# A change to a kernel

A Trainium2 kernel in raw Bass. Each change is traced through the code before it is run; then its result is given, and at the end why.

## The inputs

From the reference program:

~~~python
kernel_name = 'mk_decoder_postln_d1_seqx_r4_e786a2'
~~~

The reference program's inputs, by name, type and shape:

~~~text
x: float32 [16, 256, 256]
ctx_1024: float32 [16, 256, 256]
L0_attn_qkv_w: float32 [768, 256]
L0_attn_qkv_b: float32 [768]
L0_attn_proj_w: float32 [256, 256]
L0_attn_proj_b: float32 [256]
L0_xattn_Wq: float32 [256, 256]
L0_xattn_bq: float32 [256]
L0_xattn_Wk: float32 [256, 256]
L0_xattn_bk: float32 [256]
L0_xattn_Wv: float32 [256, 256]
L0_xattn_bv: float32 [256]
L0_ffn_gate_w: float32 [16, 256]
L0_ffn_w_gate_up: float32 [16, 256, 256]
L0_ffn_w_down: float32 [16, 128, 256]
L0_ffn_shared_w_gate: float32 [704, 256]
L0_ffn_shared_w_up: float32 [704, 256]
L0_ffn_shared_w_down: float32 [256, 704]
L0_ffn_shared_gate_w: float32 [1, 256]
~~~

## The kernel

This version passes the check below. Parts that the changes do not touch are left out, as marked.

~~~python
from contextlib import ExitStack
import numpy as np
import concourse.bass as bass
from concourse import mybir
P = 128
ALU = mybir.AluOpType
ACT = mybir.ActivationFunctionType
AX = mybir.AxisListType
F32 = mybir.dt.float32
F32R = mybir.dt.float32r
I32 = mybir.dt.int32
NB = 16
N = 256
D = 256
H = 16
HD = D // H
TT = N // P
KC = D // P
TILES = NB * TT
# ... lines 20 to 27 stand in the diff
NR = E + 2
BLOCKS = 2 * NB * N // P + E - 1
CLEAR = -(-BLOCKS // NB)
LOG_P = P.bit_length() - 1
FF = 704
FC = -(-FF // P)
FF_PAD = FC * P
class Step:
    def __init__(self, turn, c, unroll=2):
        self.turn, self.c, self.unroll, self.static = turn, c, unroll, isinstance(turn, int)
        self.n = unroll * turn + c
        self.par = c % 2
    def __add__(self, k):
        return Step(self.turn, self.c + k, self.unroll)
    def __sub__(self, k):
        return Step(self.turn, self.c - k, self.unroll)
    def least(self, k):
        return not self.static or self.n >= k
    def inside(self):
        return not self.static or 0 <= self.n < NB
class Pipeline:
    def __init__(self, first, loop0, loop1, last, users, count=NB):
        self.first, self.loop0, self.loop1, self.last, self.users, self.count = first, loop0, loop1, last, users, count
        self.bank = {name: bank for name, bank, _ in users}
    def use(self, step, name):
        mine = [u for u in self.users if u[1] == self.bank[name]]
        at = [u[0] for u in mine].index(name) + 1
        upto = step.n if step.static else self.loop0
        before = sum(0 <= i + u[2] < self.count for i in range(self.first, upto) for u in mine)
        if step.static:
            return before + sum(0 <= step.n + u[2] < self.count for u in mine[:at])
        return 2 * len(mine) * step.turn + (before + (step.c - self.loop0) * len(mine) + at)
    def steps(self, eng, body, shorter=0):
# ... lines 61 to 69 stand in the diff
    todo = [(c, l, r) for c in range(chunks) for l, r in ((0, 0), (1, 0), (0, 1))]
    for n, (c, l, r) in enumerate(todo):
        last = pe.matmul(out, lhs(l, c), rhs(r, c), start=(n == 0), stop=(n == len(todo) - 1))
    return last
# ... lines 74 to 82 stand in the diff
        def sem(name):
            return ctx.enter_context(nc.semaphore(name))
# ... lines 85 to 91 stand in the diff
        x_hl = sb("x_hl", [2, KC, N], F32R)
        t1 = sb("t1", [TT, 2 * D])
# ... lines 94 to 103 stand in the diff
        o_sb = [sb(f"o_sb{p}", [GROUPS, N]) for p in range(2)]
        w_raw = sb("w_raw", [KC, 3 * D])
        no_rows = sb("no_rows", [D])
        def psum(name):
            return ctx.enter_context(nc.psum_tensor(name, [P, 512], F32))
        ps_s = [psum(f"ps_s{p}") for p in range(2)]
        ps_t = [psum(f"ps_t{p}") for p in range(2)]
        ps_o = [psum(f"ps_o{p}") for p in range(2)]
        ps_g = [psum(f"ps_g{p}") for p in range(2)]
        weights_in = sem("weights_in")
        tables_in = sem("tables_in")
        rows_zero = sem("rows_zero")
        rows_cleared = sem("rows_cleared")
# ... lines 117 to 126 stand in the diff
        x_lo = sem("x_lo")
        full = [sem(f"full{g}") for g in range(2)]
        read = [sem(f"read{g}") for g in range(2)]
        rope_b = sem("rope_b")
# ... lines 131 to 140 stand in the diff
        t_full = sem("t_full")
        exp_done = sem("exp_done")
        pv_done = sem("pv_done")
# ... lines 144 to 150 stand in the diff
        @block.sync
        def _(sp):
            sp.dma_start(w_raw[:], a["qkvT"].rearrange("(c p) n -> p c n", p=P)).then_inc(weights_in, 16)
            sp.dma_start(xT[0][:], xT_dram[:, :, 0:N]).then_inc(xT_in[0], 16)
            for tile, src in ((cos_t[:], a["cos"].rearrange("(t p) q d -> p t q d", p=P)),
                              (sin_t[:], a["sin"].rearrange("(t p) q d -> p t q d", p=P)),
# ... lines 157 to 249 stand in the diff
                pe.wait_ge(max_done, H * b.n + HALF * (c + 1))
                for q in range(TT):
                    last = pe.transpose(ps_g[BANK[name]][:, q * P:(q + 1) * P], neg_m[c][:, q, :], ident[:, :])
                last.then_inc(full[BANK[name]], 1)
            def qk(i, tile, b):
                name = f"QK{tile}"
                fill(i, name)
                if tile == 0:
                    pe.wait_ge(x_hi, b.n + 1)
                    pe.wait_ge(x_lo, b.n + 1)
                product(pe, ps_g[BANK[name]][:, :], lambda l, c: x_hl[:, l, c, tile * P:(tile + 1) * P],
# ... lines 261 to 338 stand in the diff
                    if n == 0 and t.inside():
                        maxima_out(i, "MT1", 1, t)
                    if n == 1 and x.inside():
# ... lines 342 to 395 stand in the diff
            def lo_of(i, name, hl, hi_done, b):
                dve.wait_ge(hi_done, b.n + 1)
                bank = fetch(i, name)
                dve.tensor_tensor(hl[:, 1], bank.rearrange("p (c t) -> p c t", c=KC), hl[:, 0].bitcast(F32),
# ... lines 400 to 467 stand in the diff
    pipe = Pipeline(0, 2, 16, NB + 1, [("AT", 0, 0), ("LG", 6, -2), ("S2", 1, -1), ("PJ", 2, 0), ("P2T", 3, -1),
                                       ("XK", 4, 0), ("PV2", 5, -1), ("X1T", 0, 0), ("XV", 7, 0), ("XQ", 2, 0),
                                       ("X2T", 3, -1)])
    bank, use = pipe.bank, pipe.use
    with ExitStack() as ctx:
        def sb(name, shape, dt=F32):
            return ctx.enter_context(nc.sbuf_tensor(name, [P] + shape, dt))
        def sem(name):
            return ctx.enter_context(nc.semaphore(name))
# ... lines 477 to 481 left out
        w_raw = sb("x_w_raw", [4 * KC * D + KC * P])
# ... lines 483 to 487 left out
        heads = [sb(f"heads{p}", [TT, HD + 1, HD]) for p in range(2)]
# ... lines 489 to 492 left out
        rec = sb("rec", [TT, HD])
# ... lines 494 to 516 left out
        weights_hi = sem("x_weights_hi")
        weights_lo = sem("x_weights_lo")
        consts = sem("consts")
        met_dve = sem("c_met_dve")
        met_pool = sem("c_met_pool")
# ... lines 522 to 525 left out
        read = [sem(f"x_read{g}") for g in range(8)]
# ... lines 527 to 548 left out
        staged, at = [], 0
# ... lines 550 to 562 left out
        def _(sp):
            for name, dst, raw in staged:
                sp.dma_start(raw, a[name].rearrange("(c p) n -> p c n", p=P)).then_inc(weights_in, 16)
            for tile, src in ((pj_b[:], spread("proj_b")), (xv_b[:], spread("bv")), (xq_b[:], a["bq2"]), (xk_b[:], a["bk2"])):
                sp.dma_start(tile, src).then_inc(tables_in, 16)
            def load(b):
# ... lines 569 to 572 left out
                for t in range(TT):
                    sp.dma_start(heads[b.par][:, t], one(heads_in_dram, b, "o r d w -> r (o d) w")[t * P:(t + 1) * P, 0:HD + 1]
                                 ).then_inc(heads_in[b.par], 16)
                sp.dma_start(cT[b.par][:], cT_dram[:, :, bass.ds(b.n * N, N)]).then_inc(cT_in[b.par], 16)
                sp.dma_start(xr[b.par][:], one(x_dram, b, "o p t d -> p (o t) d")).then_inc(xr_in[b.par], 16)
            def step(i):
# ... lines 579 to 583 left out
                if b.inside():
                    sp.wait_ge(x2_done, TT * b.n + TT)
                    sp.dma_start(x2_all[:, bass.ds(b.n * TT, TT), :], x2[:]).then_inc(x2_out, 16)
                    sp.wait_ge(read[bank["X2T"]], use(i, "X2T"))
                    for part in range(2):
                        sp.dma_start(x2T_hl[part].rearrange("(c p) t -> p c t", p=P)[:, :, bass.ds(b.n * N, N)],
                                     x2_hl[:, part].bitcast(F32)).then_inc(x2T_out, 16)
            pipe.steps(sp, step, 2)
            sp.wait_ge(x2_out, 16 * NB)
            sp.wait_ge(x2T_out, 32 * NB)
        @block.tensor
        def _(pe):
            def fill(i, name):
                before = use(i, name) - 1
                if not isinstance(before, int) or before > 0:
                    pe.wait_ge(read[bank[name]], before)
                return ps[bank[name]]
            def turn(i, name, out, src):
# ... lines 602 to 609 left out
            def part(m, q):
                return slice(q * P, (q + 1) * P)
            pe.wait_ge(weights_lo, len(staged))
            def step(i):
# ... lines 614 to 623 left out
                if s.inside():
                    out = fill(i, "PJ")
                    pe.wait_ge(read[bank["AT"]], use(i, "AT"))
                    halves(i, "PJ", out, D, lambda l, c, q: att_hl[:, l, c, q * P:(q + 1) * P], lambda r, c: w_pj[:, r, c, :])
                if b.inside():
                    out = fill(i, "P2T")
                    pe.wait_ge(read[bank["S2"]], use(i, "S2"))
# ... lines 631 to 636 left out
                if b.inside():
                    out = fill(i, "PV2")
                    pe.wait_ge(read[bank["XV"]], use(i - 1, "XV"))
                    pe.wait_ge(read[bank["P2T"]], use(i, "P2T"))
# ... lines 641 to 651 left out
                if r.inside():
                    out = fill(i, "LG")
                    pe.wait_ge(read[bank["X2T"]], use(i - 1, "X2T"))
                    halves(i, "LG", out, P, lambda l, c, q: x2_hl[:, l, c, q * P:(q + 1) * P], lambda r, c: w_rt[:, r, c, :])
                if s.inside():
                    out = fill(i, "XQ")
                    pe.wait_ge(read[bank["X1T"]], use(i, "X1T"))
# ... lines 659 to 665 left out
        def _(act):
            act.wait_ge(weights_in, 16 * len(staged))
            for _, dst, raw in staged:
                act.copy(dst[:, 0], raw).then_inc(weights_hi, 1)
            act.wait_ge(consts, 2)
            def fetch(i, name):
                act.wait_ge(full[bank[name]], use(i, name))
                return ps[bank[name]]
            def hi_of(i, name, dst, done):
                act.copy(dst[:, 0], fetch(i, name).rearrange("p (c t) -> p c t", c=KC)).then_inc(done, 1)
            def context_hi(b):
                act.wait_ge(cT_in[b.par], 16 * (b.turn + b.c // 2 + 1))
                act.copy(c_hl[:, 0], cT[b.par][:]).then_inc(c_hi, 1)
            def step(i):
                s, b = i, i - 1
                if s.inside():
                    if s.least(1):
                        act.wait_ge(full[bank["XV"]], use(i - 1, "XV"))
                    context_hi(s)
                    if s.least(1):
                        act.wait_ge(full[bank["PJ"]], use(i - 1, "PJ"))
                    hi_of(i, "AT", att_hl, att_hi)
                if b.inside():
                    act.wait_ge(max2_done, b.n + 1)
                    if b.least(1):
                        act.wait_ge(full[bank["P2T"]], use(i - 1, "P2T"))
# ... lines 692 to 696 left out
                    last.then_inc(read[bank["S2"]], 1)
                    if b.least(1):
                        act.wait_ge(full[bank["PV2"]], use(i - 1, "PV2"))
# ... lines 700 to 848 left out
def routing(nc, a, logits, w_gu, w_dn, w_sgu, w_sdn, pos, block_expert, w_top, w_shared):
    RAWS = 2
    BY_POOL = 10
    with ExitStack() as ctx:
        def sb(name, shape, dt=F32):
            return ctx.enter_context(nc.sbuf_tensor(name, [P] + shape, dt))
        def sem(name):
            return ctx.enter_context(nc.semaphore(name))
# ... lines 857 to 867 left out
        both = sb("both", [TILES, E])
        upto = [sb(f"upto{p}", [TILES, E]) for p in range(2)]
        rows = sb("rows", [TILES, E])
# ... lines 871 to 873 left out
        before = sb("before", [BLOCKS, E])
# ... lines 875 to 1030 left out
def feed_forward(nc, a, x2_all, x2T_hl, w_gu, w_dn, w_sgu, w_sdn, pos, block_expert, w_top, w_shared, xs, ys, out, ident):
# ... lines 1032 to 1038 left out
    with ExitStack() as ctx:
        def sb(name, shape, dt=F32):
            return ctx.enter_context(nc.sbuf_tensor(name, [P] + shape, dt))
        def sem(name):
            return ctx.enter_context(nc.semaphore(name))
# ... lines 1044 to 1046 left out
        rows = [sb(f"rows{p}", [2, D]) for p in range(RING4)]
# ... lines 1048 to 1098 left out
        met_pool = sem("h_met_pool")
        xT_dram = x2T_hl.rearrange("q (c p) t -> p q c t", p=P)
# ... lines 1101 to 1105 left out
        def expert_steps(eng, body, ahead=0, before=None):
# ... lines 1107 to 1163 left out
        def _(pe):
# ... lines 1165 to 1206 left out
            def step(k):
# ... lines 1208 to 1215 left out
                if b.least(0) and there(b):
# ... lines 1217 to 1220 left out
                    product(pe, ps_gu[b.c % 2][:, 0:D], lambda l, c: xeT_hl[b.c % 2][:, l, c, :],
                            lambda r, c: w_gu[:, bass.ds(e, 1), r, c, :].rearrange("p o n -> p (o n)")).then_inc(gu_full, 1)
# ... lines 1223 to 1229 left out
                if b.least(0) and there(b):
# ... lines 1231 to 1234 left out
                    product(pe, ps_ye[b.c % 2][:, 0:D], lambda l, c: heT_hl[b.c % 2][:, l, :],
                            lambda r, c: w_dn[:, bass.ds(e, 1), r, :].rearrange("p o n -> p (o n)"), 1).then_inc(ye_full, 1)
# ... lines 1237 to 1242 left out
        def _(act):
            def chunk(j, c):
# ... lines 1245 to 1252 left out
                act.copy(hid_hl[c % 2][:, 0], hid[c % 2][:]).then_inc(hid_hi, 1)
# ... lines 1254 to 1259 left out
            def step(k):
                if there(k):
# ... lines 1262 to 1264 left out
                    act.copy(xeT_hl[k.c % 2][:, 0], ps_xeT[k.c % 2][:, 0:D].rearrange("p (c t) -> p c t", c=KC)).then_inc(xeT_hi, 1)
# ... lines 1266 to 1272 left out
                if b.least(0) and there(b):
# ... lines 1274 to 1276 left out
                    act.copy(heT_hl[b.c % 2][:, 0], ps_heT[b.c % 2][:, 0:P]).then_inc(heT_hi, 1)
# ... lines 1278 to 1281 left out
        def _(dve):
            def chunk(j, c):
# ... lines 1284 to 1286 left out
                dve.tensor_tensor(hid[c % 2][:], hid[c % 2][:], ps_up[c % 2][:, :], ALU.mult).then_inc(hid_done, 1)
                dve.wait_ge(hid_hi, n + 1)
                dve.tensor_tensor(hid_hl[c % 2][:, 1], hid[c % 2][:], hid_hl[c % 2][:, 0].bitcast(F32), ALU.subtract).then_inc(hid_lo, 1)
            def outputs(j, g):
                dve.wait_ge(y_full, 2 * j + g + 1)
                dve.wait_ge(row_copied, GT * (2 * j + g + 1))
                for q in range(GT):
                    t = GT * (2 * j + g) + q
                    dve.scalar_tensor_tensor(out=tile(t), in0=ps_y[q][:, 0:D],
                                             scalar=w_shared[:, bass.ds(t, 1)], in1=tile(t), op0=ALU.mult,
                                             op1=ALU.add).then_inc(y_read, 1)
            def combine(j, c):
# ... lines 1299 to 1301 left out
                dve.scalar_tensor_tensor(out=v, in0=moved[c % RING4][:, 0], scalar=w_top[:, 0, bass.ds(t, 1)], in1=v, op0=ALU.mult,
                                         op1=ALU.add).then_inc(added, 1)
                dve.wait_ge(added, t + 1)
                dve.scalar_tensor_tensor(out=v, in0=moved[c % RING4][:, 1], scalar=w_top[:, 1, bass.ds(t, 1)], in1=v, op0=ALU.mult,
                                         op1=ALU.add).then_inc(summed, 1)
# ... lines 1307 to 1312 left out
            def norm(j, c):
# ... lines 1314 to 1316 left out
                dve.tensor_scalar(tile(t), tile(t), mv[c % 2][:, 0:1], rstd[c % 2][:], ALU.subtract, ALU.mult).then_inc(normed, 1)
# ... lines 1318 to 1338 left out
            def step(k):
                if there(k):
                    dve.wait_ge(xeT_hi, k.n + 1)
                    dve.tensor_tensor(xeT_hl[k.c % 2][:, 1], ps_xeT[k.c % 2][:, 0:D].rearrange("p (c t) -> p c t", c=KC),
                                      xeT_hl[k.c % 2][:, 0].bitcast(F32), ALU.subtract).then_inc(xeT_lo, 1)
                b = k - 1
                if b.least(0) and there(b):
                    dve.wait_ge(he_silu, b.n + 1)
                    dve.tensor_tensor(he[b.c % 2][:], he[b.c % 2][:], ps_gu[b.c % 2][:, P:2 * P], ALU.mult).then_inc(he_done, 1)
                b = k - 2
                if b.least(0) and there(b):
                    dve.wait_ge(heT_hi, b.n + 1)
                    dve.tensor_tensor(heT_hl[b.c % 2][:, 1], ps_heT[b.c % 2][:, 0:P], heT_hl[b.c % 2][:, 0].bitcast(F32),
                                      ALU.subtract).then_inc(heT_lo, 1)
# ... lines 1353 to 1362 left out
        def _(pool):
            pool.memset(minus_half[:], -0.5).then_inc(half_set, 1)
            pool.wait_ge(half_set, 1)
            def scatter(j, c):
# ... lines 1367 to 1370 left out
                pool.tensor_copy(where[c][:], pos[:, :, bass.ds(t, 1)].rearrange("p k o -> p (k o)")).then_inc(where_set, 1)
# ... lines 1372 to 1385 left out
            def gather(j, c):
                t = RING4 * j + c
                if not isinstance(j, int):
                    pool.wait_ge(summed, t - RING4 + 1)
                apart(pool, met_pool)
                pool.tensor_copy(where[c][:], pos[:, :, bass.ds(t, 1)].rearrange("p k o -> p (k o)")).then_inc(where_set, 1)
                pool.wait_ge(where_set, TILES + t + 1)
                apart(pool, met_pool)
                for k in range(2):
                    pool.indirect_dma_start(out=moved[c][:, k], out_offset=None, in_=ys,
                                            in_offset=bass.IndirectOffsetOnAxis(ap=where[c][:, k:k + 1], axis=0)
                                            ).then_inc(gathered[c], 16)
            def root(j, c):
                t = RING4 * j + c
                pool.wait_ge(mv_done, t + 1)
                apart(pool, met_pool)
                pool.tensor_scalar(var_e[c % 2][:], mv[c % 2][:, 1:2], EPS, None, ALU.add).then_inc(var_done, 1)
# ... lines 1403 to 1406 left out
            with pool.Fori(0, TILES // RING4 - 1) as j:
                for c in range(RING4):
                    root(j, c)
                    gather(j + 1, c)
            for c in range(RING4):
                root(TILES // RING4 - 1, c)
# ... lines 1413 to 1419 stand in the diff
    ys = dram("expert_outputs", (BLOCKS * P, D))
    with ExitStack() as ctx:
        def sb(name, shape, dt=F32):
            return ctx.enter_context(nc.sbuf_tensor(name, [P] + shape, dt))
        ident = sb("ident", [P])
        self_attention(nc, a, heads, stacks, ident, xs)
# ... lines 1426 to 1438 left out
def host_arrays(v):
    f = {k: np.ascontiguousarray(x) for k, x in v.items()}
    out = {
        "x": f["x"],
        "xT": np.ascontiguousarray(f["x"].reshape(NB * N, D).T),
        "ctxT": np.ascontiguousarray(f["ctx_1024"].reshape(NB * N, D).T),
        "qkvT": np.ascontiguousarray(f["L0_attn_qkv_w"].T),
        "qkv_b": f["L0_attn_qkv_b"],
        "projT": np.ascontiguousarray(f["L0_attn_proj_w"].T.reshape(HD, HD, D).transpose(1, 0, 2).reshape(D, D)),
# ... lines 1448 to 1486 left out
~~~

## The check

Each version is built for the chip and then run in the instruction-level simulator with its race detector on. The run must end, and the outputs must be finite and agree with the reference within bounds. A version can fail by a data race, a semaphore race, a deadlock, NaN or inf, wrong values, a read of memory that it has not written, or a refusal by the build. The simulator fills memory that was never written with NaN and refuses most reads of bytes that still belong to an earlier tile. The race detector takes semaphore waits and drains, with what follows from them, as order. Queue order serves between TensorE's matmuls and transposes, except in the row-tile case below; on another engine it does not order a compute instruction's write after an earlier compute instruction's read, whatever the distance. It also counts as data races, when nothing orders them, two engines on one PSUM bank and 32-partition quadrant, reads included; two matmuls from different row tiles of one tiling mode into one bank and quadrant; and two Pool instructions in which different Q7 cores both read or both write the same 16 partitions, the cores being counted from each operand's start partition. A wait on an engine's compute instruction covers its earlier compute instructions. Most reads of SBUF or PSUM bytes last written under another tensor's name are refused, padding included.

## Change 1, to the kernel above

~~~diff
--- before.py
+++ after.py
@@ -20,8 +20,9 @@
 GH = 4
 GROUPS = H // GH
 HALF = H // 2
-ROWS = 96
-MROW = 96
+SLOTS = 3
+ROWS = SLOTS * HD
+SIDE = P // 2
 RING = 8
 EPS = 1e-5
 E = 16
@@ -61,9 +62,10 @@
         loop1 = self.loop1 - shorter
         for i in range(self.first, self.loop0):
             body(Step(0, i))
-        with eng.Fori(0, (loop1 - self.loop0) // 2) as j:
-            body(Step(j, self.loop0))
-            body(Step(j, self.loop0 + 1))
+        if loop1 > self.loop0:
+            with eng.Fori(0, (loop1 - self.loop0) // 2) as j:
+                body(Step(j, self.loop0))
+                body(Step(j, self.loop0 + 1))
         for i in range(loop1, self.last + 1):
             body(Step(0, i))
 def product(pe, out, lhs, rhs, chunks=KC):
@@ -74,9 +76,10 @@
 def apart(eng, met):
     eng.sem_inc(met, 1)
 def self_attention(nc, a, heads_dram, stacks_dram, ident, expert_rows):
-    pipe = Pipeline(-1, 3, 15, NB + 1, [("MT1", 1, -1), ("QK0", 0, 1), ("QK1", 1, 1), ("V", 0, 1), ("QT", 1, 1),
-                                        ("KT", 0, 1), ("MT0", 1, 0)])
+    pipe = Pipeline(-2, 2, 2, NB + 1, [("MT1", 1, -1), ("QK0", 0, 2), ("QK1", 1, 2), ("V", 0, 2), ("MT0", 1, 0),
+                                       ("QT", 0, 2), ("KT", 1, 2)])
     BANK, use = pipe.bank, pipe.use
+    STACKS, VS, QUART = 3, 4, HALF // 2
     with ExitStack() as ctx:
         def sb(name, shape, dt=F32):
             return ctx.enter_context(nc.sbuf_tensor(name, [P] + shape, dt))
@@ -85,7 +88,10 @@
         w_qkv = sb("w_qkv", [2, KC, 3 * D], F32R)
         cos_t = sb("cos_t", [TT, 2, HD])
         sin_t = sb("sin_t", [TT, 2, HD])
+        cos_e = sb("cos_e", [TT, 2, P])
+        sin_e = sb("sin_e", [TT, 2, P])
         qkb = sb("qkb", [2 * D])
+        qkb_e = sb("qkb_e", [2 * D])
         roped_b = sb("roped_b", [TT, 2 * D])
         v_b = sb("v_b", [D])
         xT = [sb(f"xT{p}", [KC, N]) for p in range(2)]
@@ -94,10 +100,9 @@
         t2 = sb("t2", [TT, 2 * D])
         q_hl = sb("q_hl", [2, KC, N], F32R)
         k_hl = sb("k_hl", [2, KC, N], F32R)
-        v_st = sb("v_st", [TT, D])
-        v_aug = [sb(f"v_aug{p}", [TT, H, 32]) for p in range(2)]
-        q_stack = [sb(f"q_stack{p}", [H, N], F32R) for p in range(2)]
-        k_stack = [sb(f"k_stack{p}", [H, N], F32R) for p in range(2)]
+        v_aug = [sb(f"v_aug{p}", [TT, H, 32]) for p in range(VS)]
+        q_stack = [sb(f"q_stack{p}", [HALF, N], F32R) for p in range(STACKS)]
+        k_stack = [sb(f"k_stack{p}", [HALF, N], F32R) for p in range(STACKS)]
         neg_m = [sb(f"neg_m{c}", [TT, P]) for c in range(2)]
         m_rows = [sb(f"m_rows{c}", [N], F32R) for c in range(2)]
         probs = sb("probs", [RING, TT, N])
@@ -117,10 +122,7 @@
         weights_hi = sem("weights_hi")
         weights_lo = sem("weights_lo")
         zeroed = sem("zeroed")
-        stacks_zero = sem("stacks_zero")
         stacks_ones = sem("stacks_ones")
-        q_zero = sem("q_zero")
-        met_pool = sem("q_met_pool")
         bias_step = sem("bias_step")
         xT_in = [sem(f"xT_in{p}") for p in range(2)]
         x_hi = sem("x_hi")
@@ -131,10 +133,9 @@
         roped = sem("roped")
         q_hi = sem("q_hi")
         k_hi = sem("k_hi")
-        v_aug_done = sem("v_aug_done")
-        q_out = sem("q_out")
-        k_out = sem("k_out")
-        stack_in = [sem(f"stack_in{c}") for c in range(2)]
+        q_out = [sem(f"q_out{p}") for p in range(2)]
+        k_out = [sem(f"k_out{p}") for p in range(2)]
+        stack_in = [sem(f"stack_in{p}") for p in range(STACKS)]
         m_in = [sem(f"m_in{c}") for c in range(2)]
         s_full = sem("s_full")
         max_done = sem("max_done")
@@ -144,7 +145,7 @@
         o_read = sem("o_read")
         o_out = [sem(f"o_out{p}") for p in range(2)]
         xT_dram = a["xT"].rearrange("(c p) t -> p c t", p=P)
-        heads_out = heads_dram.rearrange("(g r) t -> r g t", r=P)
+        heads_out = heads_dram.rearrange("(c g r) t -> c r g t", c=2, r=SIDE)
         def spread(name, lo, hi):
             return a[name].rearrange("(o n) -> o n", o=1)[:, lo:hi].broadcast_to([P, hi - lo])
         block = ctx.enter_context(nc.Block())
@@ -157,93 +158,104 @@
                               (ident[:], a["ident"]),
                               (qkb[:], spread("qkv_b", 0, 2 * D)), (v_b[:], spread("qkv_b", 2 * D, 3 * D))):
                 sp.dma_start(tile, src).then_inc(tables_in, 16)
+            def maxima_in(b, half):
+                for c in range(2):
+                    row = SIDE * c + ROWS
+                    sp.dma_start(q_stack[b.n % STACKS][row:row + 1, QUART * half:QUART * (half + 1), :].bitcast(F32),
+                                 m_rows[half][QUART * c:QUART * (c + 1), :].bitcast(F32)).then_inc(m_in[half], 16)
+            def parts_out(b, kind, parts, order, done):
+                for slot, part in enumerate(order):
+                    image = stacks_dram[b.par, kind][:, HD * slot:HD * slot + HD, :].rearrange("c d (s t) -> (d s) c t", t=N)
+                    sp.dma_start(image, parts[:, part].bitcast(F32)).then_inc(done[b.par], 16)
             def step(i):
-                p, s, t, x = i + 1, i, i - 1, i - 2
+                p, l, s, t, x = i + 2, i + 1, i, i - 1, i - 2
                 if (p + 1).inside():
-                    if p.least(1):
+                    if p.n >= 1:
                         sp.wait_ge(x_lo, p.n)
-                    sp.dma_start(xT[(p + 1).par][:], xT_dram[:, :, bass.ds((p + 1).n * N, N)]).then_inc(xT_in[(p + 1).par], 16)
+                    sp.dma_start(xT[(p + 1).par][:], xT_dram[:, :, (p + 1).n * N:(p + 2).n * N]).then_inc(xT_in[(p + 1).par], 16)
                 if t.inside():
                     sp.wait_ge(read[BANK["MT1"]], use(i, "MT1"))
-                    sp.dma_start(q_stack[t.par][MROW:MROW + 1, HALF:H, :].bitcast(F32),
-                                 m_rows[1][0:HALF, :].bitcast(F32)).then_inc(m_in[1], 16)
+                    maxima_in(t, 1)
+                if l.inside():
+                    if l.n == 0:
+                        sp.wait_ge(stacks_ones, STACKS)
+                    if l.n >= STACKS:
+                        sp.wait_ge(t_full, H * (l.n - STACKS + 1))
+                    sp.wait_ge(q_out[l.par], 16 * SLOTS * (l.n // 2 + 1))
+                    sp.wait_ge(k_out[l.par], 16 * SLOTS * (l.n // 2 + 1))
+                    for kind, stack in ((0, q_stack), (1, k_stack)):
+                        for c in range(2):
+                            sp.dma_start(stack[l.n % STACKS][SIDE * c:SIDE * c + ROWS].rearrange("r s t -> r (s t)").bitcast(F32),
+                                         stacks_dram[l.par, kind, c]).then_inc(stack_in[l.n % STACKS], 16)
                 if x.inside():
                     sp.wait_ge(o_read, GROUPS * x.n + GROUPS)
-                    sp.dma_start(heads_out[:, :, bass.ds(x.n * N, N)], o_sb[x.par][:]).then_inc(o_out[x.par], 16)
+                    for c in range(2):
+                        sp.dma_start(heads_out[c][:, :, x.n * N:(x + 1).n * N], o_sb[x.par][SIDE * c:SIDE * (c + 1)]
+                                     ).then_inc(o_out[x.par], 16)
+                if s.inside():
+                    sp.wait_ge(read[BANK["MT0"]], use(i, "MT0"))
+                    maxima_in(s, 0)
                 if p.inside():
                     sp.wait_ge(read[BANK["QT"]], use(i, "QT"))
-                    for part in range(2):
-                        sp.dma_start(stacks_dram[p.par, 0, part].rearrange("(c r) t -> r c t", r=P),
-                                     q_hl[:, part].bitcast(F32)).then_inc(q_out, 16)
+                    if p.n >= 2:
+                        sp.wait_ge(stack_in[(p - 2).n % STACKS], 64 * ((p - 2).n // STACKS + 1))
+                    parts_out(p, 0, q_hl, (0, 1, 0), q_out)
                     sp.wait_ge(read[BANK["KT"]], use(i, "KT"))
-                    for part in range(2):
-                        sp.dma_start(stacks_dram[p.par, 1, part].rearrange("(c r) t -> r c t", r=P),
-                                     k_hl[:, part].bitcast(F32)).then_inc(k_out, 16)
-                    if p.static and p.n < 2:
-                        sp.wait_ge(stacks_ones, 2)
-                        sp.wait_ge(q_zero, 2)
-                    sp.wait_ge(q_out, 32 * p.n + 32)
-                    sp.wait_ge(k_out, 32 * p.n + 32)
-                def stack_half(c):
-                    if p.least(2):
-                        sp.wait_ge(t_full, t.n * H + HALF * (c + 1))
-                    for kind, stack, order in ((0, q_stack, (0, 1, 0)), (1, k_stack, (0, 0, 1))):
-                        for slot, part in enumerate(order):
-                            rows = stacks_dram[p.par, kind, part].rearrange("(h d) t -> d h t", d=HD)
-                            sp.dma_start(stack[p.par][HD * slot:HD * slot + HD, HALF * c:HALF * c + HALF, :].bitcast(F32),
-                                         rows[:, HALF * c:HALF * c + HALF, :]).then_inc(stack_in[c], 16)
-                if p.inside():
-                    stack_half(0)
-                if s.inside():
-                    sp.wait_ge(read[BANK["MT0"]], use(i, "MT0"))
-                    sp.dma_start(q_stack[s.par][MROW:MROW + 1, 0:HALF, :].bitcast(F32),
-                                 m_rows[0][0:HALF, :].bitcast(F32)).then_inc(m_in[0], 16)
-                if p.inside():
-                    stack_half(1)
-            pipe.steps(sp, step, 2)
+                    parts_out(p, 1, k_hl, (0, 0, 1), k_out)
+            pipe.steps(sp, step)
             for p in range(2):
-                sp.wait_ge(o_out[p], 16 * NB // 2)
+                sp.wait_ge(o_out[p], 32 * NB // 2)
             sp.wait_ge(rows_cleared, 16 * NB)
         @block.tensor
         def _(pe):
             def fill(i, name):
                 before = use(i, name) - 1
-                if not isinstance(before, int) or before > 0:
+                if before > 0:
                     pe.wait_ge(read[BANK[name]], before)
             def turn(i, name, src):
                 for o in range(2):
                     for n in range(2):
                         last = pe.transpose(ps_g[BANK[name]][:, (o * 2 + n) * P:(o * 2 + n + 1) * P], src(o, n), ident[:, :])
                 last.then_inc(full[BANK[name]], 1)
-            def scores_by_query(b, h):
-                if h % HALF == 0:
-                    pe.wait_ge(stack_in[h // HALF], 96 * b.n + 96)
-                if b.least(1) or h >= 2:
-                    pe.wait_ge(max_done, H * b.n + h - 1)
-                for t in range(TT):
-                    last = pe.matmul(ps_s[h % 2][:, t * N:(t + 1) * N], q_stack[b.par][0:ROWS, h, t * P:(t + 1) * P],
-                                     k_stack[b.par][0:ROWS, h, :], start=True, stop=True)
-                last.then_inc(s_full, 1)
-            def scores_by_key(b, h):
-                if h % HALF == 0:
-                    pe.wait_ge(m_in[h // HALF], 16 * b.n + 16)
-                if b.least(1) or h >= 2:
-                    pe.wait_ge(exp_done, H * b.n + h - 1)
-                for t in range(TT):
-                    last = pe.matmul(ps_t[h % 2][:, t * N:(t + 1) * N], k_stack[b.par][0:MROW + 1, h, t * P:(t + 1) * P],
-                                     q_stack[b.par][0:MROW + 1, h, :], start=True, stop=True)
-                last.then_inc(t_full, 1)
-            def outputs(b, g):
+            def scores(s, t, n):
+                side, slab = n % 2, n // 2
+                q_rows = slice(SIDE * side, SIDE * side + ROWS)
+                k_rows = slice(SIDE * (1 - side), SIDE * (1 - side) + ROWS + 1)
+                if s.inside():
+                    if n == 0:
+                        pe.wait_ge(stack_in[s.n % STACKS], 64 * (s.n // STACKS + 1))
+                    if H * s.n + n >= 2:
+                        pe.wait_ge(max_done, H * s.n + n - 1)
+                if t.inside():
+                    if n % HALF == 0:
+                        pe.wait_ge(m_in[n // HALF], 32 * t.n + 32)
+                    if H * t.n + n >= 2:
+                        pe.wait_ge(exp_done, H * t.n + n - 1)
+                for k in range(TT):
+                    if s.inside():
+                        q, kk = q_stack[s.n % STACKS], k_stack[s.n % STACKS]
+                        by_query = pe.matmul(ps_s[n % 2][:, k * N:(k + 1) * N], q[q_rows, slab, k * P:(k + 1) * P],
+                                             kk[q_rows, slab, :], start=True, stop=True)
+                        if k == TT - 1:
+                            by_query.then_inc(s_full, 1)
+                    if t.inside():
+                        q, kk = q_stack[t.n % STACKS], k_stack[t.n % STACKS]
+                        by_key = pe.matmul(ps_t[n % 2][:, k * N:(k + 1) * N], kk[k_rows, slab, k * P:(k + 1) * P],
+                                           q[k_rows, slab, :], start=True, stop=True)
+                        if k == TT - 1:
+                            by_key.then_inc(t_full, 1)
+            def outputs(i, b, g):
                 pe.wait_ge(exp_done, H * b.n + GH * (g + 1))
                 if g == 0:
-                    pe.wait_ge(v_aug_done, b.n + 1)
-                if b.least(1) or g >= 2:
+                    pe.wait_ge(read[BANK["V"]], use(i - 3, "V"))
+                if GROUPS * b.n + g >= 2:
                     pe.wait_ge(o_read, GROUPS * b.n + g - 1)
-                for t in range(TT):
+                for k in range(TT):
                     for j in range(GH):
-                        h = GH * g + j
-                        last = pe.matmul(ps_o[g % 2][32 * j:32 * j + 32, 0:N], v_aug[b.par][:, t, h, :],
-                                         probs[:, h % RING, t, :], start=(t == 0), stop=(t == TT - 1))
+                        side, slab = j // 2, 2 * g + j % 2
+                        slot = 2 * slab + 1 - side
+                        last = pe.matmul(ps_o[g % 2][32 * j:32 * j + 32, 0:N], v_aug[b.n % VS][:, k, HALF * side + slab, :],
+                                         probs[:, slot % RING, k, :], start=(k == 0), stop=(k == TT - 1))
                 last.then_inc(pv_done, 1)
             def maxima_turned(i, name, c, b):
                 fill(i, name)
@@ -261,78 +273,82 @@
                         lambda r, c: w_qkv[:, r, c, 0:2 * D]).then_inc(full[BANK[name]], 1)
             pe.wait_ge(weights_lo, 1)
             pe.wait_ge(tables_in, 5 * 16)
-            pe.wait_ge(zeroed, 2)
             def step(i):
-                p, s, t, x = i + 1, i, i - 1, i - 2
+                p, s, t, x = i + 2, i, i - 1, i - 2
+                if s.n == 0:
+                    pe.wait_ge(zeroed, 2)
+                    pe.wait_ge(stacks_ones, STACKS)
                 for n in range(H):
-                    if s.inside():
-                        scores_by_query(s, n)
-                    if t.inside():
-                        scores_by_key(t, n)
+                    scores(s, t, n)
                     if n == 0 and t.inside():
                         maxima_turned(i, "MT1", 1, t)
                     if n == 1 and x.inside():
-                        outputs(x, GROUPS - 1)
+                        outputs(i, x, GROUPS - 1)
                     if n == 1 and p.inside():
                         qk(i, 0, p)
-                    if n == 2 and p.inside():
+                    if n == 4 and p.inside():
                         qk(i, 1, p)
-                    if n == 3 and p.inside():
+                    if n == 5 and t.inside():
+                        outputs(i, t, 0)
+                    if n == 7 and p.inside():
                         fill(i, "V")
                         for q in range(TT):
                             last = product(pe, ps_g[BANK["V"]][:, q * D:(q + 1) * D],
                                            lambda l, c: x_hl[:, l, c, q * P:(q + 1) * P],
                                            lambda r, c: w_qkv[:, r, c, 2 * D:3 * D])
                         last.then_inc(full[BANK["V"]], 1)
-                    if n == 5 and t.inside():
-                        outputs(t, 0)
-                    if n == 5 and p.inside():
+                    if n == 8 and s.inside():
+                        maxima_turned(i, "MT0", 0, s)
+                    if n == 9 and t.inside():
+                        outputs(i, t, 1)
+                    if n == 10 and p.inside():
                         fill(i, "QT")
                         pe.wait_ge(roped, TT * p.n + TT)
                         turn(i, "QT", lambda o, m: t1[:, m, o * P:(o + 1) * P])
-                    if n == 6 and p.inside():
+                    if n == 12 and p.inside():
                         fill(i, "KT")
                         turn(i, "KT", lambda o, m: t1[:, m, D + o * P:D + (o + 1) * P])
-                    if n == 8 and s.inside():
-                        maxima_turned(i, "MT0", 0, s)
-                    if n == 9 and t.inside():
-                        outputs(t, 1)
                     if n == 13 and t.inside():
-                        outputs(t, 2)
+                        outputs(i, t, 2)
             pipe.steps(pe, step)
+        def by_dim(v):
+            return v.rearrange("p (o s d) -> p o d s", s=HALF, d=HD)
         @block.scalar
         def _(act):
             act.wait_ge(weights_in, 16)
-            act.copy(w_qkv[:, 0], w_raw[:]).then_inc(weights_hi, 1)
+            for c in range(KC):
+                act.copy(w_qkv[:, 0, c, 0:2 * D].rearrange("p (o d s) -> p o d s", d=HD, s=HALF), by_dim(w_raw[:, c, 0:2 * D])
+                         ).then_inc(weights_hi, 1)
+            act.copy(w_qkv[:, 0, :, 2 * D:3 * D], w_raw[:, :, 2 * D:3 * D]).then_inc(weights_hi, 1)
             def hi_of(i, name, dst, done):
                 act.wait_ge(full[BANK[name]], use(i, name))
                 act.copy(dst[:, 0], ps_g[BANK[name]].rearrange("p (c t) -> p c t", c=KC)).then_inc(done, 1)
             def group_out(b, g):
                 act.wait_ge(pv_done, GROUPS * b.n + g + 1)
-                if g == 0 and b.least(2):
-                    act.wait_ge(o_out[b.par], 16 * (b.turn + b.c // 2))
+                if g == 0 and b.n >= 2:
+                    act.wait_ge(o_out[b.par], 32 * (b.n // 2))
                 act.copy(o_sb[b.par][:, g, :], ps_o[g % 2][:, 0:N]).then_inc(o_read, 1)
             def maxima_out(i, name, c, b):
                 act.wait_ge(full[BANK[name]], use(i, name))
-                if b.least(1):
-                    act.wait_ge(m_in[c], 16 * b.n)
+                if b.n >= 1:
+                    act.wait_ge(m_in[c], 32 * b.n)
                 act.copy(m_rows[c][0:HALF, :], ps_g[BANK[name]][0:HALF, 0:N]).then_inc(read[BANK[name]], 1)
             def step(i):
-                p, s, t, x = i + 1, i, i - 1, i - 2
-                if s.inside():
-                    if s.static and s.n == 0:
+                p, s, t, x = i + 2, i, i - 1, i - 2
+                if s.inside():
+                    if s.n == 0:
                         act.wait_ge(rows_zero, 1)
-                    act.dma_start(expert_rows.rearrange("(k p) d -> p k d", p=P)[:, bass.ds(s.n * CLEAR, CLEAR), :],
+                    act.dma_start(expert_rows.rearrange("(k p) d -> p k d", p=P)[:, s.n * CLEAR:(s.n + 1) * CLEAR, :],
                                   no_rows[:].unsqueeze(1).broadcast_to([P, CLEAR, D])).then_inc(rows_cleared, 16)
                 for n in range(H):
                     if n == 0 and p.inside():
-                        act.wait_ge(xT_in[p.par], 16 * (p.turn + p.c // 2 + 1))
-                        if p.least(1):
+                        act.wait_ge(xT_in[p.par], 16 * (p.n // 2 + 1))
+                        if p.n >= 1:
                             act.wait_ge(full[BANK["V"]], use(i - 1, "V"))
                         act.copy(x_hl[:, 0], xT[p.par][:]).then_inc(x_hi, 1)
                     if t.inside():
                         act.wait_ge(t_full, H * t.n + n + 1)
-                        if n % GH == 0 and (t.least(1) or n >= RING):
+                        if n % GH == 0 and H * t.n + n >= RING:
                             act.wait_ge(pv_done, GROUPS * t.n + n // GH - 1)
                         act.activation(probs[:, n % RING], ps_t[n % 2].rearrange("p (t q) -> p t q", t=TT),
                                        ACT.Exp).then_inc(exp_done, 1)
@@ -342,54 +358,63 @@
                         group_out(x, GROUPS - 1)
                     if n == 5 and t.inside():
                         group_out(t, 0)
-                    if n == 5 and p.inside():
-                        if p.least(1):
-                            act.wait_ge(q_out, 32 * p.n)
-                        hi_of(i, "QT", q_hl, q_hi)
-                    if n == 6 and p.inside():
-                        if p.least(1):
-                            act.wait_ge(k_out, 32 * p.n)
-                        hi_of(i, "KT", k_hl, k_hi)
                     if n == 8 and s.inside():
                         maxima_out(i, "MT0", 0, s)
                     if n == 9 and t.inside():
                         group_out(t, 1)
+                    if n == 10 and p.inside():
+                        if p.n >= 1:
+                            act.wait_ge(q_out[(p - 1).par], 16 * SLOTS * ((p - 1).n // 2 + 1))
+                        hi_of(i, "QT", q_hl, q_hi)
+                    if n == 12 and p.inside():
+                        if p.n >= 1:
+                            act.wait_ge(k_out[(p - 1).par], 16 * SLOTS * ((p - 1).n // 2 + 1))
+                        hi_of(i, "KT", k_hl, k_hi)
                     if n == 13 and t.inside():
                         group_out(t, 2)
             pipe.steps(act, step)
         @block.vector
         def _(dve):
+            dve.wait_ge(weights_hi, KC + 1)
+            for c in range(KC):
+                hi = w_qkv[:, 0, c, 0:2 * D].bitcast(F32).rearrange("p (o d s) -> p o d s", d=HD, s=HALF)
+                dve.tensor_tensor(w_qkv[:, 1, c, 0:2 * D].rearrange("p (o d s) -> p o d s", d=HD, s=HALF),
+                                  by_dim(w_raw[:, c, 0:2 * D]), hi, ALU.subtract)
+            dve.tensor_tensor(w_qkv[:, 1, :, 2 * D:3 * D], w_raw[:, :, 2 * D:3 * D], w_qkv[:, 0, :, 2 * D:3 * D].bitcast(F32),
+                              ALU.subtract).then_inc(weights_lo, 1)
             for c in range(2):
                 dve.memset(neg_m[c][:], 0.0)
-            for p in range(2):
+            for p in range(VS):
                 last = dve.memset(v_aug[p][:, :, :, HD:32], 0.0)
             last.then_inc(zeroed, 1)
             dve.wait_ge(zeroed, 1)
-            for p in range(2):
+            for p in range(VS):
                 last = dve.memset(v_aug[p][:, :, :, HD:HD + 1], 1.0)
             last.then_inc(zeroed, 1)
-            dve.wait_ge(zeroed, 2)
-            dve.wait_ge(weights_hi, 1)
-            dve.tensor_tensor(w_qkv[:, 1], w_raw[:], w_qkv[:, 0].bitcast(F32), ALU.subtract).then_inc(weights_lo, 1)
+            def columns(v):
+                return v.rearrange("p (q c x) -> p q c x", q=2, c=KC)
+            def table(v, tile):
+                return v[:, tile].unsqueeze(2).broadcast_to([P, 2, KC, P])
             def rotate(out, src, tile):
-                o = out.rearrange("p (q h d) -> p q h d", q=2, d=HD)
-                s = src.rearrange("p (q h d) -> p q h d", q=2, d=HD)
-                w = sin_t[:, tile].unsqueeze(2).broadcast_to([P, 2, H, HD])
-                dve.tensor_tensor(o[:, :, :, 0:HD // 2], s[:, :, :, HD // 2:HD], w[:, :, :, 0:HD // 2], ALU.mult)
-                return dve.tensor_tensor(o[:, :, :, HD // 2:HD], s[:, :, :, 0:HD // 2], w[:, :, :, HD // 2:HD], ALU.mult)
+                o, s, w, h = columns(out), columns(src), table(sin_e, tile), P // 2
+                dve.tensor_tensor(o[:, :, :, 0:h], s[:, :, :, h:P], w[:, :, :, 0:h], ALU.mult)
+                return dve.tensor_tensor(o[:, :, :, h:P], s[:, :, :, 0:h], w[:, :, :, h:P], ALU.mult)
             def times_cos(out, src, tile):
-                return dve.tensor_tensor(out.rearrange("p (q h d) -> p q h d", q=2, d=HD),
-                                         src.rearrange("p (q h d) -> p q h d", q=2, d=HD),
-                                         cos_t[:, tile].unsqueeze(2).broadcast_to([P, 2, H, HD]), ALU.mult)
-            for p in range(2):
-                dve.memset(q_stack[p][:].bitcast(F32), 0.0).then_inc(q_zero, 1)
+                return dve.tensor_tensor(columns(out), columns(src), table(cos_e, tile), ALU.mult)
             dve.wait_ge(tables_in, 5 * 16)
             for tile in range(TT):
-                times_cos(roped_b[:, tile], qkb[:], tile)
-                rotate(t2[:, 0], qkb[:], tile).then_inc(bias_step, 1)
-                dve.wait_ge(bias_step, 2 * tile + 1)
+                for wide, thin in ((cos_e, cos_t), (sin_e, sin_t)):
+                    dve.tensor_copy(wide[:, tile].rearrange("p q (d s) -> p q d s", s=HALF),
+                                    thin[:, tile].unsqueeze(3).broadcast_to([P, 2, HD, HALF])).then_inc(bias_step, 1)
+            dve.tensor_copy(qkb_e.rearrange("p (o d s) -> p o d s", d=HD, s=HALF), by_dim(qkb[:])).then_inc(bias_step, 1)
+            ready = 2 * TT + 1
+            dve.wait_ge(bias_step, ready)
+            for tile in range(TT):
+                times_cos(roped_b[:, tile], qkb_e[:], tile)
+                rotate(t2[:, 0], qkb_e[:], tile).then_inc(bias_step, 1)
+                dve.wait_ge(bias_step, ready + 2 * tile + 1)
                 dve.tensor_tensor(roped_b[:, tile], roped_b[:, tile], t2[:, 0], ALU.add).then_inc(bias_step, 1)
-                dve.wait_ge(bias_step, 2 * tile + 2)
+                dve.wait_ge(bias_step, ready + 2 * tile + 2)
             def fetch(i, name):
                 dve.wait_ge(full[BANK[name]], use(i, name))
                 return ps_g[BANK[name]]
@@ -400,68 +425,56 @@
                                   ALU.subtract).then_inc(read[BANK[name]], 1)
             def rope(i, tile, b):
                 bank = fetch(i, f"QK{tile}")
-                if b.least(1):
+                if b.n >= 1:
                     dve.wait_ge(roped, TT * b.n)
                 times_cos(t1[:, tile], bank[:], tile)
                 rotate(t2[:, tile], bank[:], tile).then_inc(read[BANK[f"QK{tile}"]], 1)
             def step(i):
-                p, s, t, x = i + 1, i, i - 1, i - 2
+                p, s, x = i + 2, i, i - 2
                 for n in range(H):
                     if s.inside():
                         dve.wait_ge(s_full, H * s.n + n + 1)
                         c = n // HALF
-                        if n % HALF == 0 and s.least(1):
+                        if n % HALF == 0 and s.n >= 1:
                             if c == 0:
                                 dve.wait_ge(full[BANK["MT0"]], use(i - 1, "MT0"))
                             else:
                                 dve.wait_ge(full[BANK["MT1"]], use(i, "MT1"))
-                        dve.tensor_reduce(neg_m[c][:, :, n % HALF], ps_s[n % 2].rearrange("p (t k) -> p t k", t=TT),
+                        row = QUART * (n % 2) + n // 2 % QUART
+                        dve.tensor_reduce(neg_m[c][:, :, row], ps_s[n % 2].rearrange("p (t k) -> p t k", t=TT),
                                           AX.X, ALU.max, negate=True).then_inc(max_done, 1)
                     if n == 1 and p.inside():
                         rope(i, 0, p)
-                    if n == 2 and p.inside():
+                    if n == 4 and p.inside():
                         rope(i, 1, p)
-                    if n == 3 and p.inside():
+                    if n == 7 and p.inside():
                         bank = fetch(i, "V")
-                        if p.least(1):
-                            dve.wait_ge(v_aug_done, p.n)
-                        dve.tensor_tensor(v_st[:], bank.rearrange("p (t d) -> p t d", t=TT),
-                                          v_b[:].unsqueeze(1).broadcast_to([P, TT, D]), ALU.add).then_inc(read[BANK["V"]], 1)
-                    if n == 5 and p.inside():
+                        if x.inside():
+                            dve.wait_ge(pv_done, GROUPS * (x.n + 1))
+                        dve.tensor_tensor(v_aug[p.n % VS][:, :, :, 0:HD], bank.rearrange("p (t h d) -> p t h d", t=TT, d=HD),
+                                          v_b.rearrange("p (h d) -> p h d", d=HD).unsqueeze(1).broadcast_to([P, TT, H, HD]),
+                                          ALU.add).then_inc(read[BANK["V"]], 1)
+                    if n == 10 and p.inside():
                         lo_of(i, "QT", q_hl, q_hi, p)
-                    if n == 6 and p.inside():
+                    if n == 12 and p.inside():
                         lo_of(i, "KT", k_hl, k_hi, p)
             pipe.steps(dve, step)
         @block.gpsimd
         def _(pool):
             pool.memset(no_rows[:], 0.0).then_inc(rows_zero, 1)
-            for p in range(2):
-                pool.memset(k_stack[p][:].bitcast(F32), 0.0).then_inc(stacks_zero, 1)
-            pool.wait_ge(stacks_zero, 2)
-            for p in range(2):
-                pool.memset(k_stack[p][MROW:MROW + 1, :, :].bitcast(F32), 1.0).then_inc(stacks_ones, 1)
-            pool.wait_ge(stacks_ones, 2)
+            for p in range(STACKS):
+                pool.memset(k_stack[p][:].bitcast(F32), 1.0).then_inc(stacks_ones, 1)
             def step(i):
-                p, s, t, x = i + 1, i, i - 1, i - 2
+                p = i + 2
                 if p.inside():
                     pool.wait_ge(x_hi, p.n + 1)
                     pool.tensor_tensor(x_hl[:, 1], xT[p.par][:], x_hl[:, 0].bitcast(F32), ALU.subtract).then_inc(x_lo, 1)
-                if s.inside():
-                    if s.least(2):
-                        pool.wait_ge(pv_done, GROUPS * s.n - GROUPS)
-                    pool.wait_ge(read[BANK["V"]], use(i - 1, "V"))
-                    if s.static and s.n < 2:
-                        pool.wait_ge(zeroed, 2)
-                    apart(pool, met_pool)
-                    pool.tensor_copy(v_aug[s.par][:, :, :, 0:HD],
-                                     v_st.rearrange("p t (h d) -> p t h d", d=HD)).then_inc(v_aug_done, 1)
-                if p.inside():
                     for tile in range(TT):
                         pool.wait_ge(read[BANK[f"QK{tile}"]], use(i, f"QK{tile}"))
                         pool.tensor_tensor(t1[:, tile], t1[:, tile], t2[:, tile], ALU.add).then_inc(rope_b, 1)
                         pool.wait_ge(rope_b, TT * p.n + tile + 1)
-                        if p.static and p.n == 0:
-                            pool.wait_ge(bias_step, 2 * tile + 2)
+                        if p.n == 0:
+                            pool.wait_ge(bias_step, 2 * TT + 1 + 2 * tile + 2)
                         pool.tensor_tensor(t1[:, tile], t1[:, tile], roped_b[:, tile], ALU.add).then_inc(roped, 1)
             pipe.steps(pool, step)
 def cross_attention(nc, a, heads_dram, x2_all, x2T_hl, logits, ident):
@@ -1413,7 +1426,7 @@
 def layer(nc, a, out):
     def dram(name, shape):
         return nc.dram_tensor(name, shape, F32, kind="Internal").ap()
-    stacks = dram("stacks", (2, 2, 2, D, N))
+    stacks = dram("stacks", (2, 2, KC, SLOTS * HD, HALF * N))
     heads = dram("heads_out", (H * 2 * HD, NB * N))
     x2T_hl = dram("x2T_parts", (2, D, NB * N))
     xs = dram("expert_rows", (CLEAR * NB * P, D))
~~~

### Trace

1. Hunks in order.
- Constants: `SLOTS = 3`, `ROWS = 48`, `SIDE = 64`; `MROW` goes.
- `steps`: the loop is emitted only when `loop1 > loop0`.
- `self_attention`: `Pipeline(-2, 2, 2, NB + 1)` unrolls everything, projections run two batches ahead, and the users' banks change.
- Buffers: new `cos_e`, `sin_e`, `qkb_e`; `v_st` removed; four `v_aug`; three `q_stack`/`k_stack` of `[HALF, N]`.
- Semaphores: `q_out`, `k_out` become per parity, `stack_in` per slot; several are removed.
- `heads_out` is split by side.
- sp: `maxima_in`, `parts_out`, stack loads.
- PE: `scores` merges both score products on partitions 0 and 64; the projection slots move.
- ACT and DVE: weights are permuted, tables widened, V goes directly to `v_aug`.
- Pool: `k_stack` is filled with ones; the V copy is dropped.
- `stacks` gets a new DRAM shape.

2. Steps. With `first=-2`, `loop0=loop1=2`, bodies run for -2..1 and then 2..17, all with turn 0, so `n = c` is an int and the plain comparisons `p.n >= 1` are legal. In the cross pipeline 14 > 2 still emits its loop. In `self_attention`, `use` always takes the static branch.

3. Head layout. Column `o*128 + d*8 + s` holds head `8o+s`, dim d. Weights use `by_dim` ("p (o s d) -> p o d s") on both hi and lo, with o = 4. The half-rotation of d becomes a split at x = 64, which `rotate` uses; the tables expand d to (d s). The bias goes through `qkb_e`. Each operand needs at most three free dims (4,16,8 or 2,2,128 with a zero step). These agree.

4. DRAM image. `stacks_dram[par, kind][:, 16*slot:16*slot+16, :]` viewed "(d s) c t": d steps 8·256 = 2048 and s steps 256, so they merge. Source `parts[:, part]` is [128, 2, 256]. The load gives side c rows 48 by 2048. Orders (0,1,0) and (0,0,1) give hi·hi + lo·hi + hi·lo over 48 rows.

5. Do two row tiles meet in one PSUM bank? For slot n, by_query uses side n%2 into `ps_s[n % 2]`; by_key uses side 1-n%2 into `ps_t[n % 2]`. So `ps_s[0]` sees only rows 0.., `ps_s[1]` only 64.., and `ps_t` the reverse. Every bank keeps one row tile, and both k halves share it. K is 48 or 49 from partition 0 or 64, which fits a 64-row strip; the Trainium skill allows row starts at 0/32/64/96. Completion counts on `s_full` and `t_full` alternate sides, but the Trainium skill's TensorE page states matmuls end in program order.

6. Maxima. DVE writes column `QUART*(n%2) + n//2 % QUART`: n=9 gives column 4, half 1, side 1, slab 4. `maxima_in(b, 1)` sends rows 4:8 to partition 112, slabs 4:8, so row 4 lands at slab 4. By_key slot 8 reads side 1, slab 4, after `m_in[1] >= 32t+32`, two DMAs of 16. Row 48/112 of `k_stack` stays 1.0 because loads touch 0:48 and 64:112; `stacks_ones` is waited for by sp at l=0 and by PE at s=0. `m_rows` reuse waits on `32*b.n`. Rows 49:64 are never read.

7. Outputs. For j=2, g=1: side 1, slab 2, slot 4, head 10. Slot 4 by_key reads side 1, slab 2. Group slots are 4g..4g+3, matching `exp_done ... GH*(g+1)`. The result at partition 64 goes to row 256 + g·64 = 320 = 10·32. `heads_out` "(c g r)" with r=64 agrees. `o_out` gets 32 per batch; the final wait is 256.

8. Stack ring. Batch l loads into slot l%3 after `t_full >= H*(l-2)`, so batch l-3's key products have ended, and PE's earlier query products with them. sp runs it at i=l-1, when PE's step i-1 = l-2 has finished t = l-3: reachable. `q_out[par]` holds 48·(l//2+1), three DMAs per batch; parity reuse by p first waits `stack_in[(p-2)%3] >= 64*(...)`, so neither the image nor the count overlaps. `q_hl` is rewritten only after `q_out[(p-1).par]`.

9. Does sp's order deadlock at a middle step, i=5? MT1(4) needs PE n=0, whose scores need `stack_in` for batch 5 (sp step 4) and `m_in[0]` for batch 4 (sp step 4). Stack load 6 needs parts issued in step 4. Output 3 needs PE n=1. MT0(5) needs PE n=8, which needs `m_in[1]` for batch 4, already issued. QT(7) needs n=10, KT n=12. ACT's waits `q_out[(p-1).par]` and `o_out` refer to DMAs of earlier sp steps. No cycle.

10. The ps_g banks. Bank 0 in PE order: QK0 n=1, V 7, QT 10. Bank 1: MT1 0, QK1 4, MT0 8, KT 12. The list order is the same per bank. Each `fill` waits for the previous reader, so mixed ACT and DVE increments on `read[1]` cannot swap. DVE and ACT visit them at the same n. First trip, i=-2: only p=0 runs; last, i=17: only `outputs(x, 3)`, its copy and store.

11. `v_aug`. Slot p%4 was last read by batch p-4 = x; DVE waits `pv_done >= GROUPS*(x.n+1)`, met by PE n=1 before n=7. The reader waits `use(i-3, "V")`: batch i-1 was projected in step i-3. The pads and ones are covered by `zeroed >= 2` at s=0. Only columns 0:16 are rewritten.

12. Could t1 be overwritten early? The removed `rope` guards matter: `times_cos` writes `t1` while PE's KT may read it. DVE waited on `full` for KT in `lo_of` at n=12 of the previous step, and `roped >= TT*b.n` covers Pool. `x_hl` waits for the previous V on ACT, and Pool follows through `x_hi`.

13. Setup counts. `weights_hi` reaches KC+1 = 3, as DVE waits. `bias_step`: 2·TT+1 = 5, then 7 and 9; Pool waits 7 and 9. ACT and DVE do not wait on each other in a circle: ACT copies first. Pool's memsets all start at partition 0, so cores keep their own partitions, and dropping `met_pool` with the V copy leaves no orphan wait printed.

14. Space. Stacks shrink 16 KiB, `v_st` 2 KiB; `v_aug` grows 8, tables 4, `qkb_e` 2. Net fall of 4 KiB.

15. Weighing. No fault was found. The riskiest new access is the paired row-tile products; the indexing `ps_s[n % 2]` with `side = n % 2`, and `1 - side` for `ps_t[n % 2]`, closes it. What remains is legality of float32r in 64-row strips, on which the Trainium skill does not say. The forecast is a pass.

Verdict before the run: it passes the check (chance of passing: 80 in 100).

### Result

The version passed the check. It also gave the right result on a Trainium2 chip.

## Why change 1 passed

A near version failed with a data race:

~~~text
RaceCondition: Serialization hazard (Pool instruction with Q7 core 2 writing SBUF partitions 32-47 then Pool instruction with Q7 core 0 writing SBUF partitions 32-47): the earlier instruction is Pool instruction #5 and engine Pool is only synchronized with Pool instructions through #4 when the current instruction issues; two Q7 cores both reading, or both writing, the same 16 SBUF partitions at the same time can corrupt data and hang the Pool engine (seen on trn2 hardware). Make the Pool engine wait for the earlier instruction's completion before it issues the current one.
Earlier instruction:
[cut]
~~~

From that version to this one:

~~~diff
--- before.py
+++ after.py
@@ -179,5 +179,5 @@
                 if l.inside():
                     if l.n == 0:
-                        sp.wait_ge(stacks_ones, 2 * STACKS)
+                        sp.wait_ge(stacks_ones, STACKS)
                     if l.n >= STACKS:
                         sp.wait_ge(t_full, H * (l.n - STACKS + 1))
@@ -278,5 +278,5 @@
                 if s.n == 0:
                     pe.wait_ge(zeroed, 2)
-                    pe.wait_ge(stacks_ones, 2 * STACKS)
+                    pe.wait_ge(stacks_ones, STACKS)
                 for n in range(H):
                     scores(s, t, n)
@@ -464,6 +464,5 @@
             pool.memset(no_rows[:], 0.0).then_inc(rows_zero, 1)
             for p in range(STACKS):
-                for c in range(2):
-                    pool.memset(k_stack[p][SIDE * c + 32:SIDE * (c + 1), :, :].bitcast(F32), 1.0).then_inc(stacks_ones, 1)
+                pool.memset(k_stack[p][:].bitcast(F32), 1.0).then_inc(stacks_ones, 1)
             def step(i):
                 p = i + 2
~~~

The easiest place to break was Pool's setup of the ones row. The row sits at partitions 48 and 112 of each `k_stack`, which invites a memset of only part of the tensor.

This version writes `pool.memset(k_stack[p][:].bitcast(F32), 1.0)`. Like `pool.memset(no_rows[:], 0.0)`, it starts at partition 0, so each core writes the same 16 partitions in every memset, and no wait is needed between them.

The near version wrote `k_stack[p][SIDE * c + 32:SIDE * (c + 1), :, :]`, starting at partitions 32 and 96. The message gives the rule: two cores may not both write one 16-partition group without a completion wait. The tensors need not be the same.

With start 32, core 0 writes 32-47. Core 2 reaches 32-47 only from a start of 0, so the earlier instruction is likely the `no_rows` memset; the cut message does not name the pair.

The kernel before the change also started a memset at `MROW`, 96, but `pool.wait_ge(stacks_zero, 2)` protected it. The change removes that wait, and the full-width memset makes it unnecessary. The loads then overwrite rows 0:48 and 64:112, leaving ones in rows 48 and 112.

The trace in hindsight. Step 13 decided it: "Pool's memsets all start at partition 0, so cores keep their own partitions".

Two side statements are false. Step 12 says "The removed `rope` guards"; none is removed: `b.least(1)` became `b.n >= 1`, and `dve.wait_ge(roped, TT * b.n)` stays. Step 10 says of i=-2 "only p=0 runs"; sp also starts the `xT` load of batch 1 there, under `(p + 1).inside()`. Neither changes a conclusion.

The other counts hold on recounting: 64 per `stack_in` load, 32 per `m_in` and `o_out` batch, `bias_step` 5, 7 and 9, and a net fall of 4 KiB.

The doubt left in step 15, float32r products from partitions 0 and 64, is settled by the right result on the chip.

To carry over. When a change drops a wait between Pool instructions or narrows a Pool memset to some partitions, compare the start partitions of neighbouring Pool operands, even of different tensors. Different starts can put two Q7 cores on the same 16 partitions, and if both read or both write them, a completion wait or an explicit drain is needed.
